# A change to a kernel

A Trainium2 kernel in Tile for eight cores. Each change is traced through the code before it is run; then its result is given, and at the end why.

## The inputs

From the reference program:

~~~python
kernel_name = 'mk_xattn_ffn_d1_seqx_r4_3fc444'
~~~

The reference program's inputs, by name, type and shape, before any split over the cores:

~~~text
x: bfloat16 [128, 128, 256]
ctx_1024: bfloat16 [128, 128, 256]
L0_xattn_Wq: bfloat16 [256, 256]
L0_xattn_Wk: bfloat16 [256, 256]
L0_xattn_Wv: bfloat16 [256, 256]
L0_xattn_lambda_q1: bfloat16 [8]
L0_xattn_lambda_q2: bfloat16 [8]
L0_xattn_lambda_k1: bfloat16 [8]
L0_xattn_lambda_k2: bfloat16 [8]
L0_ffn_gate_w: bfloat16 [16, 256]
L0_ffn_w_gate: bfloat16 [16, 256, 128]
L0_ffn_w_up: bfloat16 [16, 256, 128]
L0_ffn_w_down: bfloat16 [16, 128, 256]
L0_ffn_ws_gate: bfloat16 [256, 128]
L0_ffn_ws_up: bfloat16 [256, 128]
L0_ffn_ws_down: bfloat16 [128, 256]
~~~

## The kernel

This version passes the check below. Parts that the changes do not touch are left out, as marked.

~~~python
from collections import deque
# ... lines 2 to 7 stand in the diff
U32 = mybir.dt.uint32
I32 = mybir.dt.int32
ACT = mybir.ActivationFunctionType
ALU = mybir.AluOpType
AX = mybir.AxisListType
P = 128
NB = 16
# ... lines 15 to 24 stand in the diff
    x_in, ctx_in = ins["x"], ins["ctx_1024"]
# ... lines 26 to 66 stand in the diff
        nc.vector.memset(onesh[:], 1.0)
        ident = cp.tile([P, P], BF, name="ident")
        nc.gpsimd.affine_select(ident[:], ones[:], pattern=[[1, P]], compare_op=ALU.is_equal, fill=0.0, base=0, channel_multiplier=-1)
        identh = cp.tile([P, P], F16, name="identh")
# ... lines 71 to 98 stand in the diff
                for c in range(2):
                    nc.tensor.transpose(pt[:, kk * D + c * P:kk * D + (c + 1) * P], wnat[nm][:, c, kk * P:(kk + 1) * P], ident[:])
# ... lines 101 to 114 stand in the diff
        nm1 = pp.tile([P, NB], F32, name="nm1")
        nm2 = pp.tile([P, NB], F32, name="nm2")
        rs1 = pp.tile([P, NB], F32, name="rs1")
        st2 = pp.tile([P, NB, 6], F32, name="st2")
        mv2 = pp.tile([P, NB, 2], F32, name="mv2")
        ve2 = pp.tile([P, NB], F32, name="ve2")
        rs2 = pp.tile([P, NB], F32, name="rs2")
        Rall = pp.tile([P, NB, 32], F32, name="Rall")
# ... lines 123 to 141 stand in the diff
        live = [0]
        done = [-1]
        tail = [False]
        def acq(n=1):
            while live[0] + n > 3:
                yield
            live[0] += n
        def rel(n=1):
            live[0] -= n
        def rest(n):
            for _ in range(n):
                yield
        def prep(gi):
            grp = GROUPS[gi]
            n = len(grp)
            b0 = grp[0]
            gs = slice(b0, b0 + n)
            for b in grp:
                nc.vector.bn_stats(st1[:, b, :], x_sb[:, b, :])
                nc.vector.bn_aggr(mv1[:, b, :], st1[:, b, :])
                yield
# ... lines 163 to 170 stand in the diff
                for i in range(2):
                    for kk in range(2):
                        nc.tensor.transpose(pt[:, (kk * 2 + i) * P:(kk * 2 + i + 1) * P], ctx_sb[:, b0 + h + i, kk * P:(kk + 1) * P], ident[:])
                yield
                nc.vector.tensor_copy(cT[:, :, h * P:(h + 2) * P], pt[:, 0:512].rearrange("p (k t) -> p k t", k=2))
                rel()
                yield
# ... lines 178 to 184 stand in the diff
            for h in range(0, n, 2):
                yield from acq()
                pt = ms("ptx", F16)
                for i in range(2):
                    for kk in range(2):
                        nc.tensor.transpose(pt[:, (kk * 2 + i) * P:(kk * 2 + i + 1) * P], xns[h + i][:, kk * P:(kk + 1) * P], identh[:])
                yield
                nc.vector.tensor_copy(xT[:, :, h * P:(h + 2) * P], pt[:, 0:512].rearrange("p (k t) -> p k t", k=2))
                rel()
# ... lines 194 to 201 stand in the diff
                    pq = ms("pq")
                    for kk in range(2):
                        nc.tensor.matmul(pq[:, 0:n * P], w[:, kk, c * P:(c + 1) * P], src[:, kk, :], start=(kk == 0), stop=(kk == 1))
                    yield
                    nc.vector.tensor_copy(dst[:, c, :], pq[:, 0:n * P])
                    rel()
                    yield
                if dst is QT:
                    qx = Qx[gi % 2]
                    for j in range(4):
                        nc.sync.dma_start(qx[bass.ds(j, 32, step=4), j, :, 0:n * P], QT[bass.ds(j, 32, step=4), :, :])
            for h in range(0, n, 2):
                yield from acq()
                pv = ms("pv")
                for i in range(2):
                    for kk in range(2):
# ... lines 218 to 224 stand in the diff
                G[b] = (qx, KT, bi)
        cur = {}
# ... lines 227 to 233 stand in the diff
                lo = 32 * (2 * rr + r2)
                nc.tensor.matmul(
                    sc[:, r2, :].rearrange("p (j t) -> p j t", j=4),
                    KT[lo:lo + 32, c, bi * P:(bi + 1) * P],
                    qx[lo:lo + 32, :, c, bi * P:(bi + 1) * P],
                    start=True, stop=True)
            s0 = c * 16 + rr * 8
            nc.scalar.activation(E[:, s0:s0 + 8, :], sc[:].rearrange("p a (j t) -> p (a j) t", t=P), ACT.Exp, scale=0.35355339059327373)
# ... lines 242 to 248 stand in the diff
            for s in range(8 * rr, 8 * rr + 8):
                nc.tensor.matmul(av[:, s, :], E[:, c * 16 + s, :], va[:, c * 8 + s // 2, :], start=True, stop=True)
        def norm(b, c):
            A = cur[b][1]
            av = avt[0]
            cs = slice(c * 16, c * 16 + 16)
            nc.vector.reciprocal(Rall[:, b, cs], av[:, :, 16])
            nc.vector.tensor_tensor(A[:, cs, :], av[:, :, 0:16], Rall[:, b, cs].unsqueeze(2).to_broadcast([P, 16, 16]), ALU.mult)
        posted = [-1]
        def post(b):
# ... lines 259 to 265 stand in the diff
            yield
            yield
            nc.vector.bn_stats(st2[:, b, :], x1[:, b, :])
            nc.vector.bn_aggr(mv2[:, b, :], st2[:, b, :])
            nc.vector.tensor_scalar(ve2[:, b:b + 1], mv2[:, b, 1:2], 1e-5, None, ALU.add)
            yield
            nc.gpsimd.tensor_tensor(rs2[:, b:b + 1], ve2[:, b:b + 1], mh[:, 0:1], ALU.pow)
            yield
            yield
            nc.vector.scalar_tensor_tensor(nm2[:, b:b + 1], mv2[:, b, 0:1], -1.0, rs2[:, b:b + 1], ALU.mult, ALU.mult)
            nc.gpsimd.tensor_scalar(xn2[:, b, :], x1[:, b, :], rs2[:, b:b + 1], nm2[:, b:b + 1], ALU.mult, ALU.add)
            yield
            yield
# ... lines 279 to 298 stand in the diff
                for kk in range(2):
                    nc.tensor.matmul(pl[:, i * NE:(i + 1) * NE], xn2T[:, kk, b * P:(b + 1) * P], gwT[:, kk, :], start=(kk == 0), stop=(kk == 1))
            yield
            nc.vector.tensor_copy(L[:].rearrange("p b e -> p (b e)"), pl[:, 0:nb * NE])
            rel()
            for i in range(nb):
                nc.vector.max(M8[:, i, :], L[:, i, :])
                if i % 3 == 2:
                    yield
            for i in range(nb):
                nc.vector.max_index(I8[:, i, :], M8[:, i, :], L[:, i, :])
                if i % 3 == 2:
                    yield
            If = pp.tile([P, nb, 2], F32, name=f"If{ci}")
            nc.vector.tensor_copy(If[:], I8[:, :, 0:2])
            m1 = pp.tile([P, nb, NE], BF, name=f"m1{ci}")
            m2 = pp.tile([P, nb, NE], BF, name=f"m2{ci}")
            iob = io[:].unsqueeze(1).to_broadcast([P, nb, NE])
            for m, i in ((m1, 0), (m2, 1)):
                nc.vector.tensor_tensor(m[:], iob, If[:, :, i:i + 1].to_broadcast([P, nb, NE]), ALU.is_equal)
            G["m", ci] = (m1, m2)
            sg = pp.tile([P, nb, 2], F32, name=f"sg{ci}")
# ... lines 321 to 323 left out
        def weights(ci):
            sg, M8 = G["w", ci], G["M8", ci]
            nb = len(CHUNKS[ci])
            nc.vector.tensor_scalar(sg[:], M8[:, :, 0:2], -1.0, 80.0, ALU.mult, ALU.min)
            yield
            nc.scalar.activation(sg[:], sg[:], ACT.Exp)
            yield
            nc.vector.tensor_scalar(sg[:], sg[:], 1.0, None, ALU.add)
            nc.vector.reciprocal(sg[:], sg[:])
            sm = pp.tile([P, nb], F32, name=f"sm{ci}")
            nc.vector.tensor_tensor(sm[:], sg[:, :, 0], sg[:, :, 1], ALU.add)
            yield
            nc.vector.tensor_scalar(sm[:], sm[:], 1e-20, None, ALU.add)
            nc.vector.reciprocal(sm[:], sm[:])
            nc.vector.scalar_tensor_tensor(sg[:], sm[:].unsqueeze(2).to_broadcast([P, nb, 2]), 2.5, sg[:], ALU.mult, ALU.mult)
            yield
        def act_h(pg, pu, n, h):
            if tail[0]:
                s = wk.tile([P, 512], BF, tag="sil", name="sil")
                nc.scalar.activation(s[:, 0:n], pg, ACT.Silu)
                yield
                nc.vector.tensor_tensor(h, s[:, 0:n], pu, ALU.mult)
            else:
# ... lines 347 to 353 stand in the diff
            bs = CHUNKS[ci]
            for i in range(0, len(bs), 4):
                n = min(4, len(bs) - i) * P
                t0 = bs[i] * P
                yield from acq(2)
                pg, pu = ms("pg"), ms("pu")
                for pz, z in ((pg, 0), (pu, 1)):
                    for kk in range(2):
                        nc.tensor.matmul(pz[:, 0:n], wgu[z][:, NE, kk, :], xn2T[:, kk, t0:t0 + n], start=(kk == 0), stop=(kk == 1))
                yield
                yield from act_h(pg[:, 0:n], pu[:, 0:n], n, hsh[:, i * P:i * P + n])
                rel(2)
                yield
        TM = 2 * 6 + 15
        xsd, yd = [], []
        for ci in range(2):
            xsd.append(dp.tile([TM * P, D], F16, name=f"xsd{ci}"))
            yd.append(dp.tile([TM * P, D], BF, name=f"yd{ci}"))
        def par(gens, width):
            act = []
            gens = deque(gens)
            while gens or act:
                if gens and len(act) < width:
                    act.append(gens.popleft())
                for g in list(act):
                    if next(g, "end") == "end":
                        act.remove(g)
                yield
        def tiles(ci, t0, n, xs, et, yv):
            yield from acq()
# ... lines 384 to 390 stand in the diff
            rel()
            yield
            yield from acq(2)
            ev = []
            for i in range(n):
                ev.append(nc.values_load(et[0:1, t0 + i:t0 + i + 1], engines=[ET.PE], min_val=0, max_val=NE - 1, skip_runtime_bounds_check_because="clamped to 15 by the min above and a count of true comparisons is never negative"))
            pg, pu = ms("pg"), ms("pu")
            for pz, z in ((pg, 0), (pu, 1)):
                for i in range(n):
                    for kk in range(2):
                        nc.tensor.matmul(pz[:, i * P:(i + 1) * P], wgu[z][:, bass.ds(ev[i], 1), kk, :].rearrange("p a m -> p (a m)"), xsT[:, kk, i * P:(i + 1) * P], start=(kk == 0), stop=(kk == 1))
                yield
            h = wk.tile([P, 512], BF, name="h")
            yield from act_h(pg[:, 0:n * P], pu[:, 0:n * P], n * P, h[:, 0:n * P])
            rel(2)
            yield
            Y = wk.tile([P, 4, D], BF, name="Y")
            for i in range(0, n, 2):
                m = min(2, n - i)
                yield from acq()
                py = ms("py")
                for q in range(m):
                    nc.tensor.matmul(py[:, q * D:(q + 1) * D], h[:, (i + q) * P:(i + q + 1) * P], wd[:, bass.ds(ev[i + q], 1), :].rearrange("p a h -> p (a h)"), start=True, stop=True)
                yield
                nc.scalar.copy(Y[:, i:i + m, :], py[:, 0:m * D].rearrange("p (s d) -> p s d", d=D))
                rel()
            nc.sync.dma_start(yv[:, t0:t0 + n, :], Y[:, 0:n, :])
            yield
        def comb(ci, i, b, slu, hsh):
            sg = G["w", ci]
            Yg = wk.tile([P, 2, D], BF, bufs=4, name="Yg")
            dg = wk.tile([P, 2, P], BF, bufs=4, name="dg")
            for k in range(2):
                nc.gpsimd.indirect_dma_start(Yg[:, k, :], None, yd[ci][:], bass.IndirectOffsetOnAxis(slu[:, k, i:i + 1], 0))
                nc.gpsimd.tensor_scalar(dg[:, k, :], ident[:], sg[:, i, k:k + 1], None, ALU.mult)
                yield
            yield from rest(3 if tail[0] else 6)
            yield from acq()
            po = ms("po")
            nc.tensor.matmul(po[:, 0:D], hsh[:, i * P:(i + 1) * P], wd[:, NE, :], start=True, stop=False)
            for k in range(2):
# ... lines 432 to 446 stand in the diff
            nc.vector.tensor_tensor(M[:], m1[:], m2[:], ALU.add)
            yield
            yield from acq()
            pc = ms("pc", parts=NE)
            for i in range(nb):
                nc.tensor.matmul(pc[:, 0:P], M[:, i, :], ones[:], start=(i == 0), stop=(i == nb - 1))
            yield
            md = pp.tile([NE, P], I32, name=f"md{ci}")
            nc.vector.tensor_scalar(md[:], pc[:, 0:P], 127.0, None, ALU.add)
            rel()
            nc.vector.tensor_scalar(md[:], md[:], -128, None, ALU.bitwise_and)
            nt = pp.tile([NE, P], BF, name=f"nt{ci}")
            nc.vector.tensor_copy(nt[:], md[:])
            yield
            yield from acq(2)
            pr = ms("pr")
            nc.tensor.matmul(pr[:, 0:nb * NE], su[:], M[:].rearrange("p b e -> p (b e)"), start=True, stop=False)
            for i in range(nb - 1):
                nc.tensor.matmul(pr[:, (i + 1) * NE:nb * NE].rearrange("p (b e) -> p b e", e=NE), ones[:], M[:, i:i + 1, :].to_broadcast([P, nb - 1 - i, NE]), start=False, stop=False)
            nc.tensor.matmul(pr[:, 0:nb * NE].rearrange("p (b e) -> p b e", e=NE), nt[:], su[0:NE, 0:NE].unsqueeze(1).to_broadcast([NE, nb, NE]), start=False, stop=True)
            pcum = ms("pcum", parts=NE)
            nc.tensor.matmul(pcum[:, 0:T], lti[:], nt[:, 0:T], start=True, stop=True)
            yield
            prv = pr[:, 0:nb * NE].rearrange("p (b e) -> p b e", e=NE)
            sl = pp.tile([P, 2, nb], F32, name=f"sl{ci}")
            tmps = []
            for k, m in enumerate((m1, m2)):
                tmp = wk.tile([P, 6, NE], F32, name="tmp")
                nc.vector.tensor_tensor(tmp[:, 0:nb, :], m[:], prv, ALU.mult)
                tmps.append(tmp)
            cm = pp.tile([NE, T], BF, name=f"cm{ci}")
            nc.vector.tensor_tensor(cm[:], pcum[:, 0:T], iot[:, 0:T], ALU.is_le)
            rel(2)
            for k in range(2):
                nc.vector.reduce_sum(sl[:, k, :], tmps[k][:, 0:nb, :], axis=AX.X)
            slu = pp.tile([P, 2, nb], U32, name=f"slu{ci}")
            nc.vector.tensor_copy(slu[:], sl[:])
            yield
            yield from acq()
            pe = ms("pe")
            nc.tensor.matmul(pe[0:1, 0:T], ones[0:NE, 0:1], cm[:], start=True, stop=True)
            yield
            et = pp.tile([1, T], I32, name=f"et{ci}")
            nc.vector.tensor_scalar(et[:], pe[0:1, 0:T], 15.0, None, ALU.min)
            rel()
            hsh = pp.tile([P, nb * P], BF, name=f"hsh{ci}")
# ... lines 493 to 507 left out
            yield from par([scat(), rest_of()], 2)
            xs = wk.tile([P, TM, D], F16, bufs=1, tag="xs", name="xs")
            xv = xsd[ci][0:T * P, :].rearrange("(s p) d -> p s d", p=P)
            for lo in range(0, T, 9):
                hi = min(T, lo + 9)
                nc.sync.dma_start(xs[:, lo:hi, :], xv[:, lo:hi, :])
            yield from rest(3 if tail[0] else 6)
            yv = yd[ci][0:T * P, :].rearrange("(s p) d -> p s d", p=P)
            yield from par([tiles(ci, t0, min(4, T - t0), xs, et, yv) for t0 in range(0, T, 4)], 2)
            yield from rest(3 if tail[0] else 6)
            yield from par([comb(ci, i, b, slu, hsh) for i, b in enumerate(bs)], 4)
        def dense(ci):
            bs = CHUNKS[ci]
            nb = len(bs)
            yield from gate(ci)
            yield from weights(ci)
# ... lines 524 to 526 left out
            route = pp.tile([P, nb, NE], BF, name="route")
            r2 = pp.tile([P, nb, NE], BF, name="r2")
            for m, k, d in ((m1, 0, route), (m2, 1, r2)):
                nc.vector.tensor_tensor(d[:], m[:], sg[:, :, k:k + 1].to_broadcast([P, nb, NE]), ALU.mult)
            nc.vector.tensor_tensor(route[:], route[:], r2[:], ALU.add)
            yield from acq()
            prt = ms("prt", BF, parts=NE)
            for i in range(nb):
                nc.tensor.transpose(prt[:, i * P:(i + 1) * P], route[:, i, :], ident[:])
            rT = pp.tile([NE, nb * P], BF, name="rT")
            nc.vector.tensor_copy(rT[:], prt[:, 0:nb * P])
            rel()
            rD = dp.tile([NE, nb * P], BF, name="rD")
            nc.sync.dma_start(rD[:], rT[:])
            rBs = [Qx[(len(GROUPS) + hf) % 2][:].rearrange("p j c t -> p (j c t)").rearrange("p (e t) -> p e t", e=NE) for hf in range(2)]
            for hf in range(2):
                for q in range(2):
                    nc.sync.dma_start(rBs[hf][:, 8 * q:8 * q + 8, :], rD[8 * q:8 * q + 8, hf * 256:(hf + 1) * 256].unsqueeze(0).to_broadcast([P, 8, 256]))
            yield
            plan = [(hf, es_) for hf in range(nb // 2) for es_ in [[NE]] + [[2 * q, 2 * q + 1] for q in range(8)]]
            pos = {}
            def fin_down(hf, es_, h2):
                if es_[0] == NE:
                    pos[hf] = ps_av.tile([P, 2, D], F32, tag="av", name="po")
                po = pos[hf]
                for t in range(2):
                    for q, e in enumerate(es_):
                        nc.tensor.matmul(po[:, t, :], h2[:, q * 256 + t * P:q * 256 + (t + 1) * P], wd[:, e, :], start=(es_[0] == NE and t == 0), stop=(e == NE - 1 and t == 1))
                if es_[-1] == NE - 1:
# ... lines 556 to 561 stand in the diff
                gu = ps_sc.tile([P, 2, 512], F32, tag="sc", name="gu")
                n = len(es_) * 256
                for z in range(2):
                    for q, e in enumerate(es_):
                        for kk in range(2):
                            nc.tensor.matmul(gu[:, z, q * 256:(q + 1) * 256], wgu[z][:, e, kk, :], xn2T[:, kk, t0:t0 + 256], start=(kk == 0), stop=(kk == 1))
                if pend:
                    fin_down(*pend.popleft())
                h2 = wk.tile([P, 512], BF, bufs=3, name="h2")
                s = wk.tile([P, 512], BF, tag="sil", name="sil")
                nc.scalar.activation(s[:, 0:n], gu[:, 0, 0:n], ACT.Silu)
                if es_[0] < NE:
                    hh = wk.tile([P, 512], BF, name="hh")
                    nc.vector.tensor_tensor(hh[:], s[:], gu[:, 1, :], ALU.mult)
                    nc.vector.tensor_tensor(h2[:].rearrange("p (e t) -> p e t", e=2), hh[:].rearrange("p (e t) -> p e t", e=2), rBs[hf][:, es_[0]:es_[0] + 2, :], ALU.mult)
                else:
                    nc.vector.tensor_tensor(h2[:, 0:n], s[:, 0:n], gu[:, 1, 0:n], ALU.mult)
                pend.append((hf, es_, h2))
                yield
            while pend:
                fin_down(*pend.popleft())
        def run(g):
            for _ in g:
                pass
        posts, bg = [], []
        def preps_all():
            for gi in range(1, len(GROUPS)):
                yield from prep(gi)
        pgen = preps_all()
        def rnd():
            for g in list(posts):
                if next(g, "end") == "end":
                    posts.remove(g)
            next(pgen, None)
            if len(GROUPS[cur_g[0]]) == 2:
                next(pgen, None)
            for g in list(bg):
# ... lines 599 to 607 stand in the diff
                rnd()
            for b in grp:
                for c in range(2):
                    for rr in range(2):
                        scores(b, c, rr)
                        rnd()
                        if prev is not None:
                            avs(prev[0], prev[1], rr)
                        rnd()
                        if prev is not None and rr == 1:
                            norm(*prev)
                            if prev[1] == 1:
                                posts.append(post(prev[0]))
                    prev = (b, c)
                for ci, ch in enumerate(CHUNKS[:2]):
                    if b == ch[-1]:
                        bg.append(sparse(ci))
            done[0] = gi
        for rr in range(2):
            avs(prev[0], prev[1], rr)
            rnd()
# ... lines 629 to 639 stand in the diff
~~~

## The check

Each version is built for the chip and then run in the instruction-level simulator with its race detector on. The run must end, and the outputs must be finite and agree with the reference within bounds. A version can fail by a data race, a semaphore race, a deadlock, NaN or inf, wrong values, a read of memory that it has not written, or a refusal by the build. The simulator fills memory that was never written with NaN and refuses most reads of bytes that still belong to an earlier tile. Tile gives a tile its slot at its first write; tiles of one tag take their slots in the order in which the code first writes them, while other ready work may be reordered; a deadlock over slots is found when the kernel is built.

## Change 1, to the kernel above

~~~diff
--- before.py
+++ after.py
@@ -2,6 +2,7 @@
 import concourse.bass as bass
 import concourse.tile as tile
 from concourse import mybir
+from concourse.replica_groups import CoreAddress, get_dma_mask_from_physical, logical_to_physical_core_id
 BF = mybir.dt.bfloat16
 F16 = mybir.dt.float16
 F32 = mybir.dt.float32
@@ -15,10 +16,15 @@
 D = 256
 NE = 16
 GROUPS = [[0, 1], [2, 3], [4, 5, 6, 7], [8, 9, 10, 11], [12, 13, 14, 15]]
+R_LO = 1e-30
 CHUNKS = [list(range(0, 6)), list(range(6, 12)), list(range(12, 16))]
 def input_shard_spec():
     s = ("core_a", "core_b", "hbm")
     return {"x": (s, None, None), "ctx_1024": (s, None, None)}
+def to_rank0(arm):
+    phys = logical_to_physical_core_id(arm.logical - arm.logical % 8, arm.pa.node_id)
+    a = CoreAddress.from_physical(phys)
+    return a.pnc, a.rid, get_dma_mask_from_physical(arm.pa.phys, phys)
 def kernel(tc, ins, outs):
     nc = tc.nc
     out = outs[0]
@@ -26,41 +32,39 @@
     from contextlib import ExitStack
     with ExitStack() as es:
         ET = mybir.EngineType
-        es.enter_context(tc.manual_schedule(engines={ET.PE, ET.Activation, ET.DVE, ET.Pool}))
+        es.enter_context(tc.manual_schedule(engines={ET.PE, ET.Activation, ET.DVE, ET.Pool, ET.SP}))
         cp = es.enter_context(tc.tile_pool(name="const", bufs=1))
         pp = es.enter_context(tc.tile_pool(name="persist", bufs=1))
         wk = es.enter_context(tc.tile_pool(name="work", bufs=2))
+        es_att = ExitStack()
         dp = es.enter_context(tc.tile_pool(name="dram", bufs=1, space=bass.MemoryType.DRAM))
         ps_sc = es.enter_context(tc.tile_pool(name="ps_sc", bufs=2, space=bass.MemoryType.PSUM))
         ps_av = es.enter_context(tc.tile_pool(name="ps_av", bufs=1, space=bass.MemoryType.PSUM))
         ps_ms = es.enter_context(tc.tile_pool(name="ps_ms", bufs=3, space=bass.MemoryType.PSUM))
+        ap_ = es_att.enter_context(tc.tile_pool(name="attn", bufs=1))
+        wa = es_att.enter_context(tc.tile_pool(name="wattn", bufs=2))
         def ms(name, dt=F32, parts=P):
             return ps_ms.tile([parts, 512 if dt == F32 else 1024], dt, tag="ms", name=name)
         x_sb = pp.tile([P, NB, D], BF, name="x_sb")
-        ctx_sb = pp.tile([P, NB, D], BF, name="ctx_sb")
-        wnat = {}
-        for gi, grp in enumerate(GROUPS):
-            lo, hi = grp[0], grp[-1] + 1
-            nc.sync.dma_start(x_sb[:, lo:hi, :], x_in[lo:hi].rearrange("b t d -> t b d"))
-            nc.scalar.dma_start(ctx_sb[:, lo:hi, :], ctx_in[lo:hi].rearrange("b t d -> t b d"))
-            if gi == 0:
-                for nm, q in (("Wq", nc.sync), ("Wk", nc.scalar), ("Wv", nc.sync)):
-                    w = pp.tile([P, 2, D], BF, name="nat" + nm)
-                    q.dma_start(w[:], ins["L0_xattn_" + nm][:, :].rearrange("(c p) i -> p c i", p=P))
-                    wnat[nm] = w
-        lv = pp.tile([P, 4, 8], BF, name="lv")
+        ctx_sb = ap_.tile([P, NB, D], BF, name="ctx_sb")
+        wnat = {nm: ap_.tile([P, 2, D], BF, name="nat" + nm) for nm in ("Wq", "Wk", "Wv")}
+        def ldx(gi, qx_, qc_):
+            lo, hi = GROUPS[gi][0], GROUPS[gi][-1] + 1
+            qx_.dma_start(x_sb[:, lo:hi, :], x_in[lo:hi].rearrange("b t d -> t b d"))
+            qc_.dma_start(ctx_sb[:, lo:hi, :], ctx_in[lo:hi].rearrange("b t d -> t b d"))
+        def ldw(nm, q):
+            q.dma_start(wnat[nm][:], ins["L0_xattn_" + nm][:, :].rearrange("(c p) i -> p c i", p=P))
+        ldx(0, nc.sync, nc.scalar)
+        ldw("Wq", nc.sync)
+        ldw("Wk", nc.scalar)
+        ldw("Wv", nc.sync)
+        lv = ap_.tile([P, 4, 8], BF, name="lv")
         for i, nm in enumerate(("lambda_q1", "lambda_k1", "lambda_q2", "lambda_k2")):
             nc.scalar.dma_start(lv[:, i, :], ins["L0_xattn_" + nm].rearrange("(o n) -> o n", o=1).to_broadcast([P, 8]))
-        gnat = pp.tile([NE, D], BF, name="gnat")
-        nc.sync.dma_start(gnat[:], ins["L0_ffn_gate_w"][:, :])
+        ldx(1, nc.sync, nc.sync)
+        gnat = ap_.tile([NE, D], BF, name="gnat")
         wgu = [cp.tile([P, NE + 1, 2, P], BF, name=f"wgu{z}") for z in range(2)]
         wd = cp.tile([P, NE + 1, D], BF, name="wd")
-        nc.scalar.dma_start(wgu[0][:, 0:NE, :, :], ins["L0_ffn_w_gate"][:, :, :].rearrange("e (c p) m -> p e c m", p=P))
-        nc.sync.dma_start(wgu[1][:, 0:NE, :, :], ins["L0_ffn_w_up"][:, :, :].rearrange("e (c p) m -> p e c m", p=P))
-        nc.scalar.dma_start(wgu[0][:, NE, :, :], ins["L0_ffn_ws_gate"][:, :].rearrange("(c p) m -> p c m", p=P))
-        nc.sync.dma_start(wgu[1][:, NE, :, :], ins["L0_ffn_ws_up"][:, :].rearrange("(c p) m -> p c m", p=P))
-        nc.scalar.dma_start(wd[:, 0:NE, :], ins["L0_ffn_w_down"][:, :, :].rearrange("e m h -> m e h"))
-        nc.sync.dma_start(wd[:, NE, :], ins["L0_ffn_ws_down"][:, :])
         ones = cp.tile([P, P], BF, name="ones")
         nc.vector.memset(ones[:], 1.0)
         onesh = cp.tile([P, P], F16, name="onesh")
@@ -71,28 +75,19 @@
         nc.gpsimd.affine_select(identh[:], onesh[:], pattern=[[1, P]], compare_op=ALU.is_equal, fill=0.0, base=0, channel_multiplier=-1)
         mh = cp.tile([P, 4], F32, name="mh")
         nc.vector.memset(mh[:], -0.5)
-        Qx = []
-        for i in range(2):
-            q = pp.tile([P, 4, 2, 512], BF, name=f"Qx{i}")
-            (nc.vector if i == 0 else nc.gpsimd).memset(q[:], 0.0)
-            Qx.append(q)
-        Va = []
-        for i in range(8):
-            v = pp.tile([P, NE, 17], BF, name=f"Va{i}")
-            nc.gpsimd.memset(v[:], 1.0)
-            Va.append(v)
+        Va = ap_.tile([P, 8, NE, 17], BF, name="Va")
+        nc.vector.memset(Va[:, :, :, 16:17], 1.0)
+        Qx = [pp.tile([P, 4, 2, 512], BF, name=f"Qx{i}") for i in range(2)]
+        nc.vector.memset(Qx[0][:, 0:2], 0.0)
+        nc.gpsimd.memset(Qx[0][:, 2:4], 0.0)
         su = cp.tile([P, P], BF, name="su")
-        nc.gpsimd.affine_select(su[:], ones[:], pattern=[[1, P]], compare_op=ALU.is_gt, fill=0.0, base=0, channel_multiplier=-1)
         lti = cp.tile([NE, NE], BF, name="lti")
-        nc.gpsimd.affine_select(lti[:], ones[0:NE, 0:NE], pattern=[[1, NE]], compare_op=ALU.is_ge, fill=0.0, base=0, channel_multiplier=-1)
         io = cp.tile([P, NE], F32, name="io")
-        nc.gpsimd.iota(io[:], pattern=[[1, NE]], base=0, channel_multiplier=0, allow_small_or_imprecise_dtypes=True)
         iot = cp.tile([NE, 40], F32, name="iot")
-        nc.gpsimd.iota(iot[:], pattern=[[P, 40]], base=0, channel_multiplier=0, allow_small_or_imprecise_dtypes=True)
         zt = cp.tile([P, D], F16, name="zt")
-        nc.vector.memset(zt[:], 0.0)
+        jm = cp.tile([P, 4], F32, name="jm")
         WT = {}
-        for nm in ("Wq", "Wk", "Wv"):
+        def wtrans(nm):
             wt = cp.tile([P, 2, D], BF, name="T" + nm)
             pt = ms("ptw", BF)
             for kk in range(2):
@@ -101,14 +96,46 @@
             if nm == "Wv":
                 nc.vector.tensor_copy(wt[:].rearrange("p k d -> p (k d)"), pt[:, 0:512])
             else:
-                nc.vector.tensor_copy(
+                nc.scalar.copy(
                     wt[:].rearrange("p k (g i j) -> p (k g) i j", i=8, j=4),
                     pt[:, 0:512].rearrange("p (g j i) -> p g i j", i=8, j=4))
             WT[nm] = wt
+        def late_setup():
+            nc.gpsimd.memset(Qx[1][:, 0:2], 0.0)
+            nc.vector.memset(Qx[1][:, 2:4], 0.0)
+            nc.vector.memset(zt[:], 0.0)
+            nc.gpsimd.affine_select(su[:], ones[:], pattern=[[1, P]], compare_op=ALU.is_gt, fill=0.0, base=0, channel_multiplier=-1)
+            yield
+            nc.gpsimd.affine_select(lti[:], ones[0:NE, 0:NE], pattern=[[1, NE]], compare_op=ALU.is_ge, fill=0.0, base=0, channel_multiplier=-1)
+            nc.gpsimd.iota(io[:], pattern=[[1, NE]], base=0, channel_multiplier=0, allow_small_or_imprecise_dtypes=True)
+            nc.gpsimd.iota(iot[:], pattern=[[P, 40]], base=0, channel_multiplier=0, allow_small_or_imprecise_dtypes=True)
+            nc.vector.reduce_sum(jm[:], ident[:].rearrange("p (a j) -> p j a", j=4), axis=AX.X)
+            yield
+        def late_loads():
+            ldx(2, nc.sync, nc.sync)
+            yield from rest(3)
+            nc.sync.dma_start(gnat[:], ins["L0_ffn_gate_w"][:, :])
+            ldx(3, nc.sync, nc.sync)
+            yield from rest(4)
+            ldx(4, nc.sync, nc.sync)
+            for h in range(2):
+                for z, nm in ((0, "w_gate"), (1, "w_up")):
+                    yield from rest(3)
+                    nc.sync.dma_start(wgu[z][:, 8 * h:8 * h + 8, :, :].rearrange("p e c m -> p e (c m)"), ins["L0_ffn_" + nm][8 * h:8 * h + 8].rearrange("e (p c) m -> p e (c m)", c=2))
+                yield from rest(3)
+                nc.sync.dma_start(wd[:, 8 * h:8 * h + 8, :], ins["L0_ffn_w_down"][8 * h:8 * h + 8].rearrange("e m h -> m e h"))
+            yield from rest(2)
+            nc.sync.dma_start(wgu[0][:, NE, :, :].rearrange("p c m -> p (c m)"), ins["L0_ffn_ws_gate"][:, :].rearrange("(p c) m -> p (c m)", c=2))
+            nc.sync.dma_start(wgu[1][:, NE, :, :].rearrange("p c m -> p (c m)"), ins["L0_ffn_ws_up"][:, :].rearrange("(p c) m -> p (c m)", c=2))
+            nc.sync.dma_start(wd[:, NE, :], ins["L0_ffn_ws_down"][:, :])
+            for c2 in range(2):
+                for q in range(3):
+                    yield from rest(3)
+                    nc.sync.dma_start(xsd[c2][9 * P * q:9 * P * (q + 1), :].rearrange("(p s) d -> p s d", p=P), zt[:].unsqueeze(1).to_broadcast([P, 9, D]))
         x1 = pp.tile([P, NB, D], F32, name="x1")
         xn2 = pp.tile([P, NB, D], F16, name="xn2")
         xn2T = pp.tile([P, 2, NB * P], F16, name="xn2T")
-        ob = pp.tile([P, NB, D], BF, name="ob")
+        ob = xn2[:].bitcast(BF)
         st1 = pp.tile([P, NB, 6], F32, name="st1")
         mv1 = pp.tile([P, NB, 2], F32, name="mv1")
         ve1 = pp.tile([P, NB], F32, name="ve1")
@@ -123,19 +150,19 @@
         lamn = cp.tile([P, 1], F32, name="lamn")
         gwT = cp.tile([P, 2, NE], BF, name="gwT")
         def small_setup():
-            lp = pp.tile([P, 2, 8], F32, name="lp")
+            lp = ap_.tile([P, 2, 8], F32, name="lp")
             nc.vector.tensor_mul(lp[:, 0, :], lv[:, 0, :], lv[:, 1, :])
             nc.vector.tensor_mul(lp[:, 1, :], lv[:, 2, :], lv[:, 3, :])
-            ls = pp.tile([P, 2], F32, name="ls")
+            ls = ap_.tile([P, 2], F32, name="ls")
             nc.vector.reduce_sum(ls[:], lp[:], axis=AX.X)
-            le = pp.tile([P, 2], F32, name="le")
+            le = ap_.tile([P, 2], F32, name="le")
             nc.scalar.activation(le[:], ls[:], ACT.Exp)
             nc.vector.tensor_sub(lamn[:], le[:, 1:2], le[:, 0:1])
             nc.vector.tensor_scalar(lamn[:], lamn[:], -0.8, None, ALU.add)
             yield
             pt = ms("ptg", BF)
             for kk in range(2):
-                nc.tensor.transpose(pt[:, kk * NE:(kk + 1) * NE], gnat[:, kk * P:(kk + 1) * P], ident[0:NE, 0:NE])
+                nc.tensor.transpose(pt[:, kk * NE:(kk + 1) * NE], gnat[:].rearrange("p (d two) -> p two d", two=2)[:, kk, :], ident[0:NE, 0:NE])
             nc.vector.tensor_copy(gwT[:], pt[:, 0:2 * NE].rearrange("p (k e) -> p k e", k=2))
             yield
         G = {}
@@ -163,8 +190,8 @@
             nc.vector.tensor_scalar(ve1[:, gs], mv1[:, gs, 1], 1e-5, None, ALU.add)
             nc.gpsimd.tensor_tensor(rs1[:, gs], ve1[:, gs], mh[:, 0:n], ALU.pow)
             yield
-            xT = wk.tile([P, 2, n * P], F16, tag="xT", name="xT")
-            cT = wk.tile([P, 2, n * P], BF, tag="cT", name="cT")
+            xT = wa.tile([P, 2, n * P], F16, bufs=1, tag="xT", name="xT")
+            cT = wa.tile([P, 2, n * P], BF, bufs=1, tag="cT", name="cT")
             for h in range(0, n, 2):
                 yield from acq()
                 pt = ms("ptc", BF)
@@ -178,7 +205,7 @@
             nc.vector.scalar_tensor_tensor(nm1[:, gs], mv1[:, gs, 0], -1.0, rs1[:, gs], ALU.mult, ALU.mult)
             xns = []
             for b in grp:
-                xn = wk.tile([P, D], F16, bufs=4, name="xn")
+                xn = wa.tile([P, D], F16, bufs=4, name="xn")
                 (nc.vector if gi == 0 and b % 2 else nc.gpsimd).tensor_scalar(xn[:], x_sb[:, b, :], rs1[:, b:b + 1], nm1[:, b:b + 1], ALU.mult, ALU.add)
                 xns.append(xn)
                 yield
@@ -194,8 +221,8 @@
                 yield
             while done[0] < gi - 2:
                 yield
-            QT = wk.tile([P, 2, n * P], BF, tag="QT", name="QT")
-            KT = wk.tile([P, 2, n * P], BF, tag="KT", name="KT")
+            QT = wa.tile([P, 2, n * P], BF, tag="QT", name="QT")
+            KT = wa.tile([P, 2, n * P], BF, tag="KT", name="KT")
             for w, src, dst in ((WT["Wq"], xT, QT), (WT["Wk"], cT, KT)):
                 for c in range(2):
                     yield from acq()
@@ -218,7 +245,7 @@
                         nc.tensor.matmul(pv[:, i * D:(i + 1) * D], cT[:, kk, (h + i) * P:(h + i + 1) * P], WT["Wv"][:, kk, :], start=(kk == 0), stop=(kk == 1))
                 yield
                 for i in range(2):
-                    nc.scalar.copy(Va[(b0 + h + i) % 8][:, :, 0:16], pv[:, i * D:(i + 1) * D].rearrange("p (h d) -> p h d", d=16))
+                    nc.scalar.copy(Va[:, (b0 + h + i) % 8, :, 0:16], pv[:, i * D:(i + 1) * D].rearrange("p (h d) -> p h d", d=16))
                 rel()
                 yield
             for bi, b in enumerate(grp):
@@ -227,7 +254,7 @@
         def scores(b, c, rr):
             qx, KT, bi = G[b]
             if c == 0 and rr == 0:
-                cur[b] = (wk.tile([P, 32, P], BF, name="E"), wk.tile([P, 32, 16], F32, name="A"))
+                cur[b] = (wa.tile([P, 32, P], BF, name="E"), wa.tile([P, 32, 16], F32, name="A"))
             E = cur[b][0]
             sc = ps_sc.tile([P, 2, 512], F32, tag="sc", name="sc")
             for r2 in range(2):
@@ -242,7 +269,7 @@
         avt = {}
         def avs(b, c, rr):
             E, A = cur[b]
-            va = Va[b % 8]
+            va = Va[:, b % 8]
             if rr == 0:
                 avt[0] = ps_av.tile([P, 16, 17], F32, tag="av", name="av")
             av = avt[0]
@@ -259,7 +286,7 @@
             A = cur.pop(b)[1]
             Av = A[:].rearrange("p (h two) d -> p h two d", two=2)
             yield
-            t1 = wk.tile([P, 16, 16], F32, name="t1")
+            t1 = wa.tile([P, 16, 16], F32, name="t1")
             nc.vector.scalar_tensor_tensor(t1[:], Av[:, :, 1, :], lamn[:, 0:1], Av[:, :, 0, :], ALU.mult, ALU.add)
             yield
             (nc.vector if tail[0] else nc.gpsimd).tensor_tensor(x1[:, b, :], t1[:].rearrange("p h d -> p (h d)"), x_sb[:, b, :], ALU.add)
@@ -279,20 +306,123 @@
             yield from acq()
             pt = ms("pt2", F16)
             for kk in range(2):
-                nc.tensor.transpose(pt[:, kk * P:(kk + 1) * P], xn2[:, b, kk * P:(kk + 1) * P], identh[:])
+                nc.tensor.transpose(pt[:, kk * P:(kk + 1) * P], xn2[:, b, :].rearrange("p (d two) -> p two d", two=2)[:, kk, :], identh[:])
             yield
             nc.vector.tensor_copy(xn2T[:, :, b * P:(b + 1) * P], pt[:, 0:256].rearrange("p (k t) -> p k t", k=2))
             rel()
             posted[0] = b
             yield
+        def slow_batch(i):
+            one = lambda t: t[:, bass.ds(i, 1), :].rearrange("p a d -> p (a d)")
+            sw = lambda shape, dt, name: wa.tile(shape, dt, bufs=1, name="slow_" + name)
+            xn = sw([P, D], F16, "xn")
+            nc.vector.tensor_scalar(xn[:], one(x_sb), rs1[:, bass.ds(i, 1)], nm1[:, bass.ds(i, 1)], ALU.mult, ALU.add)
+            xTs, cTs = sw([P, 2, P], F16, "xT"), sw([P, 2, P], BF, "cT")
+            for src, dst, dt, idn in ((xn[:], xTs, F16, identh), (one(ctx_sb), cTs, BF, ident)):
+                pt = ms("slow_pt", dt)
+                for kk in range(2):
+                    nc.tensor.transpose(pt[:, kk * P:(kk + 1) * P], src[:, kk * P:(kk + 1) * P], idn[:])
+                nc.vector.tensor_copy(dst[:].rearrange("p k t -> p (k t)"), pt[:, 0:256])
+            QTs, KTs = sw([P, 2, P], BF, "QT"), sw([P, 2, P], BF, "KT")
+            for w, src, dst in ((WT["Wq"], xTs, QTs), (WT["Wk"], cTs, KTs)):
+                for c in range(2):
+                    pq = ms("slow_pq")
+                    for kk in range(2):
+                        nc.tensor.matmul(pq[:, 0:P], w[:, kk, c * P:(c + 1) * P], src[:, kk, :], start=(kk == 0), stop=(kk == 1))
+                    nc.vector.tensor_copy(dst[:, c, :], pq[:, 0:P])
+            pv = ms("slow_pv")
+            for kk in range(2):
+                nc.tensor.matmul(pv[:, 0:D], cTs[:, kk, :], WT["Wv"][:, kk, :], start=(kk == 0), stop=(kk == 1))
+            va = sw([P, NE, 17], BF, "va")
+            nc.vector.memset(va[:], 1.0)
+            nc.vector.tensor_copy(va[:, :, 0:16], pv[:, 0:D].rearrange("p (h d) -> p h d", d=16))
+            qm = sw([P, 4, 2, P], BF, "qm")
+            for j in range(4):
+                nc.vector.tensor_scalar(qm[:, j], QTs[:], jm[:, j:j + 1], None, ALU.mult)
+            A = wk.tile([P, 32, 16], F32, tag="sil", name="slow_A")
+            for c in range(2):
+                for r in range(4):
+                    lo, s0 = 32 * r, c * 16 + r * 4
+                    sc = ms("slow_sc")
+                    for j in range(4):
+                        nc.tensor.matmul(sc[:, j * P:(j + 1) * P], qm[lo:lo + 32, j, c, :], KTs[lo:lo + 32, c, :], start=True, stop=True)
+                    scv = sc[:].rearrange("p (j k) -> p j k", j=4)
+                    mx = sw([P, 4], F32, "mx")
+                    nc.vector.reduce_max(mx[:], scv, axis=AX.X)
+                    df = wk.tile([P, 4, P], F32, tag="sila", bufs=1, name="slow_df")
+                    nc.vector.tensor_tensor(df[:], scv, mx[:].unsqueeze(2).to_broadcast([P, 4, P]), ALU.subtract)
+                    e = sw([P, 4, P], BF, "e")
+                    nc.scalar.activation(e[:], df[:], ACT.Exp, scale=0.35355339059327373)
+                    pt = ms("slow_et", BF)
+                    for j in range(4):
+                        nc.tensor.transpose(pt[:, j * P:(j + 1) * P], e[:, j, :], ident[:])
+                    eT = sw([P, 4, P], BF, "eT")
+                    nc.vector.tensor_copy(eT[:].rearrange("p j t -> p (j t)"), pt[:, 0:512])
+                    av = ms("slow_av")
+                    for j in range(4):
+                        nc.tensor.matmul(av[:, j * 17:(j + 1) * 17], eT[:, j, :], va[:, (s0 + j) // 2, :], start=True, stop=True)
+                    avv = av[:, 0:68].rearrange("p (j d) -> p j d", d=17)
+                    rc = sw([P, 4], F32, "rc")
+                    nc.vector.reciprocal(rc[:], avv[:, :, 16])
+                    nc.vector.tensor_tensor(A[:, s0:s0 + 4, :], avv[:, :, 0:16], rc[:].unsqueeze(2).to_broadcast([P, 4, 16]), ALU.mult)
+            Av = A[:].rearrange("p (h two) d -> p h two d", two=2)
+            t1 = sw([P, 16, 16], F32, "t1")
+            nc.vector.scalar_tensor_tensor(t1[:], Av[:, :, 1, :], lamn[:, 0:1], Av[:, :, 0, :], ALU.mult, ALU.add)
+            xr = sw([P, D], F32, "x1")
+            nc.vector.tensor_tensor(xr[:], t1[:].rearrange("p h d -> p (h d)"), one(x_sb), ALU.add)
+            nc.vector.tensor_copy(one(x1), xr[:])
+            st, mv, sm = sw([P, 6], F32, "st"), sw([P, 2], F32, "mv"), sw([P, 3], F32, "sm")
+            nc.vector.bn_stats(st[:], xr[:])
+            nc.vector.bn_aggr(mv[:], st[:])
+            nc.vector.tensor_scalar(sm[:, 0:1], mv[:, 1:2], 1e-5, None, ALU.add)
+            nc.gpsimd.tensor_tensor(sm[:, 1:2], sm[:, 0:1], mh[:, 0:1], ALU.pow)
+            nc.vector.scalar_tensor_tensor(sm[:, 2:3], mv[:, 0:1], -1.0, sm[:, 1:2], ALU.mult, ALU.mult)
+            xn = sw([P, D], F16, "xn2")
+            nc.vector.tensor_scalar(xn[:], xr[:], sm[:, 1:2], sm[:, 2:3], ALU.mult, ALU.add)
+            nc.vector.tensor_copy(one(xn2), xn[:])
+            pt = ms("slow_p2", F16)
+            for kk in range(2):
+                nc.tensor.transpose(pt[:, kk * P:(kk + 1) * P], xn[:].rearrange("p (d two) -> p two d", two=2)[:, kk, :], identh[:])
+            nc.vector.tensor_copy(xn2T[:, :, bass.ds(i * P, P)], pt[:, 0:256].rearrange("p (k t) -> p k t", k=2))
+        def guard(ci):
+            bs = CHUNKS[ci]
+            b0, nb = bs[0], len(bs)
+            while posted[0] < bs[-1]:
+                yield
+            R = Rall[:, b0:b0 + nb, :].rearrange("p b s -> p (b s)")
+            gd = pp.tile([P, 4], F32, name=f"gd{ci}")
+            okb = pp.tile([P, 1], BF, name=f"okb{ci}")
+            nc.vector.tensor_reduce(gd[:, 0:1], R, axis=AX.X, op=ALU.min)
+            nc.vector.tensor_reduce(gd[:, 1:2], R, axis=AX.X, op=ALU.max)
+            nc.vector.tensor_scalar(gd[:, 2:3], gd[:, 0:1], R_LO, None, ALU.is_ge)
+            nc.vector.tensor_scalar(gd[:, 3:4], gd[:, 1:2], 1e30, None, ALU.is_le)
+            nc.vector.tensor_tensor(okb[:], gd[:, 2:3], gd[:, 3:4], ALU.mult)
+            yield
+            yield from acq()
+            pf = ms("pf")
+            nc.tensor.matmul(pf[0:1, 0:1], okb[:], ones[:, 0:1], start=True, stop=True)
+            yield
+            fl = pp.tile([1, 1], I32, name=f"fl{ci}")
+            nc.vector.tensor_scalar(fl[:], pf[0:1, 0:1], 127.5, None, ALU.is_lt)
+            rel()
+            yield
+            yield from acq(3)
+            fv = nc.values_load(fl[0:1, 0:1], engines=[ET.PE, ET.Activation, ET.DVE, ET.Pool, ET.SP], min_val=0, max_val=1, skip_runtime_bounds_check_because="the result of a comparison is 0 or 1")
+            with tc.If(fv > 0):
+                with tc.For_i(b0, b0 + nb) as i:
+                    slow_batch(i)
+            rel(3)
+            guarded.append(ci)
+            yield
+        guarded = []
+        fin_b = set()
         def gate(ci):
             bs = CHUNKS[ci]
             nb = len(bs)
             L = pp.tile([P, nb, NE], F32, name=f"L{ci}")
             M8 = pp.tile([P, nb, 8], F32, name=f"M8{ci}")
             I8 = pp.tile([P, nb, 8], U32, name=f"I8{ci}")
-            while posted[0] < bs[-1]:
-                yield
+            yield from guard(ci)
             yield from acq()
             pl = ms("pl")
             for i, b in enumerate(bs):
@@ -347,7 +477,7 @@
                 s = wk.tile([P, 512], F32, tag="sil", name="th")
                 nc.scalar.activation(s[:, 0:n], pg, ACT.Tanh, scale=0.5)
                 yield
-                a = wk.tile([P, 512], F32, tag="sila", name="sila")
+                a = wk.tile([P, 512], F32, tag="sila", bufs=1, name="sila")
                 nc.vector.scalar_tensor_tensor(a[:, 0:n], s[:, 0:n], 1.0, pg, ALU.add, ALU.mult)
                 nc.vector.scalar_tensor_tensor(h, a[:, 0:n], 0.5, pu, ALU.mult, ALU.mult)
         def shared(ci, hsh):
@@ -384,7 +514,7 @@
             pt = ms("pxs", F16)
             for i in range(n):
                 for kk in range(2):
-                    nc.tensor.transpose(pt[:, kk * 512 + i * P:kk * 512 + (i + 1) * P], xs[:, t0 + i, kk * P:(kk + 1) * P], identh[:])
+                    nc.tensor.transpose(pt[:, kk * 512 + i * P:kk * 512 + (i + 1) * P], xs[:, t0 + i, :].rearrange("p (d two) -> p two d", two=2)[:, kk, :], identh[:])
             yield
             xsT = wk.tile([P, 2, 512], F16, name="xsT")
             nc.vector.tensor_copy(xsT[:, :, 0:n * P], pt[:].rearrange("p (k t) -> p k t", k=2)[:, :, 0:n * P])
@@ -432,15 +562,13 @@
                 nc.tensor.matmul(po[:, 0:D], dg[:, k, :], Yg[:, k, :], start=False, stop=(k == 1))
             yield
             nc.vector.tensor_tensor(ob[:, b, :], po[:, 0:D], x1[:, b, :], ALU.add)
+            fin_b.add(b)
             rel()
             yield
         def sparse(ci):
             bs = CHUNKS[ci]
             nb = len(bs)
             T = 2 * nb + 15
-            if ci == 0:
-                for c2 in range(2):
-                    nc.sync.dma_start(xsd[c2][:].rearrange("(p s) d -> p s d", p=P), zt[:].unsqueeze(1).to_broadcast([P, TM, D]))
             yield from gate(ci)
             m1, m2 = G["m", ci]
             M = pp.tile([P, nb, NE], BF, name=f"M{ci}")
@@ -556,6 +684,7 @@
                     for t in range(2):
                         b = bs[2 * hf + t]
                         nc.vector.tensor_tensor(ob[:, b, :], po[:, t, :], x1[:, b, :], ALU.add)
+                        fin_b.add(b)
             pend = deque()
             for hf, es_ in plan:
                 t0 = bs[2 * hf] * P
@@ -599,9 +728,18 @@
                 if next(g, "end") == "end":
                     bg.remove(g)
         cur_g = [0]
-        run(prep(0))
-        run(small_setup())
+        rn = [0]
+        warm = ms("warm")
+        for i in range(28):
+            nc.tensor.matmul(warm[:, 0:P], ones[:], ones[:], start=True, stop=True)
+        p0 = prep(0)
+        for _ in range(3):
+            next(p0)
+        for nm in ("Wq", "Wk", "Wv"):
+            wtrans(nm)
+        run(p0)
         prev = None
+        bg += [late_setup(), small_setup(), late_loads()]
         for gi, grp in enumerate(GROUPS):
             cur_g[0] = gi
             while grp[-1] not in G:
@@ -629,11 +767,26 @@
         norm(*prev)
         posts.append(post(prev[0]))
         bg.insert(0, dense(2))
-        while posts or bg:
+        while 2 not in guarded:
             rnd()
-        rcv = dp.tile([P, 8, NB * D], BF, name="rcv")
-        with tc.collective(replica_groups=[list(range(8))], shared_outs=[rcv[:]], sems=1) as cc:
-            (recv,) = cc.sems
-            inc = cc.remote_dma_broadcast_einops(rcv[:], ob[:].rearrange("p b d -> p (b d)"), remote_sem=recv, repeat="R p f -> S p R f")
-            cc.wait_inc(recv, inc, acquire=[rcv[:]])
-        nc.sync.dma_start(out[:, :, :].rearrange("(r b) t d -> t r b d", r=8), rcv[:].rearrange("p r (b d) -> p r b d", d=D))
+        es_att.close()
+        fin = es.enter_context(tc.tile_pool(name="fin", bufs=1))
+        pid0 = nc.sync.partition_id()
+        ov = out[:, :, :].rearrange("(r b) t d -> t r b d", r=8)
+        def send(b0, nb):
+            ev = fin.tile([P, 8, nb, D], BF, name=f"ev{b0}")
+            with tc.collective(replica_groups=[list(range(8))], shared_outs=[ev[:]], sems=1) as cc:
+                for arm in tc.SwitchCoreId([ET.Pool]):
+                    pid, rid, mask = to_rank0(arm)
+                    r = arm.logical % 8
+                    cc.remote_dma(ev[:, r].rearrange("p b d -> p (b d)"), ob[:, b0:b0 + nb, :].rearrange("p b d -> p (b d)"), remote_sem=cc.sems[0], pid=pid, routing_id=rid, dma_engine_mask=mask)
+                    if r == 0:
+                        cc.wait_inc(cc.sems[0], 4 * 16 + 4 * 8, acquire=[ev[:]])
+            with tc.If(pid0 < 1):
+                for i in range(nb):
+                    nc.sync.dma_start(ov[:, :, b0 + i, :], ev[:, :, i, :])
+        pieces = [(0, 6), (6, 6), (12, 2), (14, 2)]
+        while posts or bg or pieces:
+            rnd()
+            while pieces and all(b in fin_b for b in range(pieces[0][0], sum(pieces[0]))):
+                send(*pieces.pop(0))
~~~

### Trace

1. Diff in order.
- Imports and `to_rank0`: core addresses. `R_LO`: a constant.
- `ET.SP` joins the manual schedule. Pools `attn` (bufs=1) and `wattn` (bufs=2) go on the closable stack `es_att`.
- Loads become `ldx`/`ldw`. Groups 0 and 1 and the three attention weights load at once. The loads of `gnat`, `wgu` and `wd` leave the prologue.
- `Va` becomes one tile, the `Qx` memsets are split, and `su`, `lti`, `io`, `iot`, `zt` and `jm` are filled in `late_setup`.
- `wtrans` is now a function. `late_loads` is a generator that holds the deferred DMAs, with `rest(n)` between them.
- `ob` aliases `xn2`. `small_setup` uses `attn` and stride-2 columns of `gnat`.
- `prep`, `scores`, `avs`, `post`: pool renames and `Va` indexing; a stride-2 transpose of `xn2`.
- `slow_batch` and `guard` are new: a values_load, an If and a For_i.
- `tiles`, `comb`, `sparse`, `dense`: stride-2 view, `fin_b`, the zeroing of `xsd` moved.
- Driver: 28 warm-up matmuls, `p0` split around `wtrans`, `bg += [late_setup(), small_setup(), late_loads()]`, four sends to rank 0.

2. Prologue order. Does `wtrans` produce `WT` before `prep(0)` reads it? Three `next(p0)` calls run bn_stats on batch 0, bn_stats on batch 1, then `ve1` and `pow`, each ending in a yield. Then `wtrans("Wq")`, `("Wk")` and `("Wv")` write `WT`. `run(p0)` goes on to the transposes and reaches `WT["Wq"]` afterwards. `wnat` was loaded by `ldw` before that. The `ms` tiles are `warm`, then three `ptw`, over three slots. `warm` has only its own matmuls to finish, and each `ptw` is released after its copy. This order holds.

3. `Va` and `Qx`. `nc.vector.memset(Va[:, :, :, 16:17], 1.0)` writes the ones column, and `nc.scalar.copy(Va[:, (b0 + h + i) % 8, :, 0:16], ...)` fills the other 16, so all 17 columns of each used slot have a writer. `Qx[0]` is memset over j 0:2 and 2:4 before `prep(0)`. `Qx[1]` is memset in the first trip of `late_setup`. Group 1's `prep` needs its two bn_stats trips, the pow trip, transposes and two projections before it issues `nc.sync.dma_start(qx[...])`. The `pgen` step in round 1 covers only the bn_stats of batch 2. The memset is therefore traced first.

4. Deferred constants. `zt` is filled in trip 1 of `late_setup`, and its first reader is the end of `late_loads`, tens of rounds later. `su`, `lti`, `io`, `iot` and `jm` are filled by round 2. Their readers are `gate`, `sparse` and `slow_batch`, which run after chunk 0 is posted, past batch 5. No reader precedes them.

5. `gnat`: who writes it before `small_setup` reads it? Formerly `nc.sync.dma_start(gnat[:], ins["L0_ffn_gate_w"][:, :])` stood in the prologue and `run(small_setup())` came after it. Now the only writer is inside `late_loads`:
`ldx(2, nc.sync, nc.sync)`, `yield from rest(3)`, then `nc.sync.dma_start(gnat[:], ...)`.
`rest(3)` yields three times. The first `next` on `late_loads` issues `ldx(2)` and stops at the first yield. The second and third stop at the other two. The fourth issues the load of `gnat`.

6. When does `small_setup` read it? Its body up to the first yield computes `lp`, `ls`, `le` and `lamn`. After that yield it takes `pt = ms("ptg", BF)` and issues `nc.tensor.transpose(..., gnat[:].rearrange(...)[:, kk, :], ident[0:NE, 0:NE])` for kk = 0, 1. There is no `acq` or wait loop between them. The read therefore falls on its second `next`.

7. Do the two generators advance together? `rnd` does `for g in list(bg): if next(g, "end") == "end": bg.remove(g)`, one step for every member in list order, with nothing that skips one.
- Round 1: late_setup trip 1; small_setup to `lamn`; late_loads issues `ldx(2)`.
- Round 2: late_setup trip 2; small_setup transposes `gnat` and copies into `gwT`; late_loads is inside `rest(3)`.
- Round 3: late_setup and small_setup end; late_loads is at its third rest.
- Round 4: late_loads issues the load of `gnat`.
`cur_g` group size doubles only `pgen`, not `bg`. `run(p0)` does not call `rnd`, so no extra step of `late_loads` comes beforehand; `bg` is filled after it.

8. Could dependency tracking repair that order? The transposes are emitted two rounds before any instruction writes `gnat`. A read-after-write edge goes only from an earlier write; here the later DMA gets at most a write-after-read edge, which keeps it behind the transpose. The transpose is therefore not moved behind the later SP load. The tile also takes its slot at its first write, and at the read there has been none. So `gnat` is read with no data in it. If the read were let through, the bytes would be NaN and would pass into `gwT` and every gate logit.

9. Remaining places. The weight split `(p c)` puts row 2p+c into chunk c, and the views `(d two)` of `xn2`, `xs` and `gnat` pick columns 2d+kk, so the contraction matches. `wgu` and `wd` finish loading in roughly 30 rounds. With eight rounds per batch, the first shared expert comes after batch 5, past round 50. The zeroing of `xsd` covers 3·9·P = 27·P rows, which equals TM·P.

10. `ob` over `xn2`: batch b's `ob` is written in `comb` or `fin_down`, after the transposes and scatter of the same chunk have read `xn2`. Both views name one tile, so the later write is tracked. Each element is 2 bytes in either dtype.

11. Guard and sends. `acq(3)` frees all `ms` slots for `slow_batch`, and `R` is fully written once `posted` reaches the chunk's end. For the sends, the count `4 * 16 + 4 * 8` = 96 rests on per-arm increments that the printed lines do not give. It is left unresolved, and it comes well after round 2 in any case.

12. Weighing. The read of `gnat` in round 2 against its first write in round 4 is certain on every schedule, and precedes the guard, the collective and the output. NaN in the logits would be its consequence, so the read is ranked first. The send's semaphore count is only possible, and later. The forecast is a failure by a read of a tile that nothing has written yet.

Verdict before the run: it reads memory that it has not written, or goes out of bounds (chance of passing: 4 in 100).

### Result

The version produced NaN or inf.

~~~text
concourse.bass_interp.WorkerFailure: Worker process crashed during simulation: 1 (exit code 1), 2 (exit code 1), 3 (exit code 1), 4 (exit code 1), 5 (exit code 1), 6 (exit code 1), 7 (exit code 1), 8 (exit code 1)
Worker 1 raised bass_rust.NonfiniteError: ptg_327 has 4096 nan elements, 100%
(The other workers' errors are in this exception's `raised`, and on stderr.)
~~~

## Trying a fix

Steps 5 to 7 found this fault. `ptg_327` is the tile of `ms("ptg", BF)`, and 4096 is P times 2 * NE, exactly its two transposes of `gnat`, so every one is NaN. The load has to be traced before the second step of `small_setup`; swapping it with `rest(3)` does that.

~~~diff
--- before.py
+++ after.py
@@ -114,6 +114,6 @@
         def late_loads():
             ldx(2, nc.sync, nc.sync)
+            nc.sync.dma_start(gnat[:], ins["L0_ffn_gate_w"][:, :])
             yield from rest(3)
-            nc.sync.dma_start(gnat[:], ins["L0_ffn_gate_w"][:, :])
             ldx(3, nc.sync, nc.sync)
             yield from rest(4)
~~~

The load of `gnat` now falls in round 1 and the transposes in round 2, so a tracked edge makes them wait for it. `ldx(3)` and everything after it keep their rounds, and no space or slot is added. `ptg` is still taken without `acq`, but in round 2 only one `ptc` is live beside it. The main risk is hidden and later: the count of 96 in `send`, which the printed lines cannot confirm, and the guard's dynamic loop. Chance of passing: 77 in 100.

The patched version failed with a semaphore race.

~~~text
concourse.bass_interp.WorkerRaceCondition: Worker process crashed during simulation: 1 (exit code 1), 4 (exit code 1), 7 (exit code 1)
Worker 1 raised bass_rust.SemaphoreRace: core 7 (I-4857) increments semaphore 255:monotonic_255 from 16 to 18 and is ordered neither after Pool (I-3966)'s wait for it >= 16 nor after core 0 (I-3959) (incremented it to 2), core 7 (I-3959) (incremented it to 4), core 6 (I-3959) (incremented it to 6), core 3 (I-3959) (incremented it to 8), core 4 (I-3959) (incremented it to 10), core 1 (I-3959) (incremented it to 12), core 5 (I-3959) (incremented it to 14), core 2 (I-3959) (incremented it to 16), which that wait counted: on hardware it may land first and be what that wait saw instead.
(The other workers' errors are in this exception's `raised`, and on stderr.)
~~~

### A second try, on top of the first

The NaN of `gnat` is gone and a second fault, which it hid, now shows. On worker 1, semaphore 255 gets 2 from each of the 8 cores (I-3959), and Pool (I-3966) waits for 16. These are likely the ready signals of the first collective in `send`. Core 7's I-4857 adds 2 more, likely for the second one. `pieces` calls `send` four times, and each `cc.remote_dma` goes only to rank 0. Nothing comes back to core 7 to show that core 0 has waited, or that the others' signals have landed there; core 7's own count does not order arrivals on core 0. The old kernel had one collective. A return path per piece or a single round of signals would repair it. One piece of NB batches gives the latter, keeps the send to rank 0, and needs no further semaphore or buffer.

~~~diff
--- before.py
+++ after.py
@@ -786,5 +786,5 @@
                 for i in range(nb):
                     nc.sync.dma_start(ov[:, :, b0 + i, :], ev[:, :, i, :])
-        pieces = [(0, 6), (6, 6), (12, 2), (14, 2)]
+        pieces = [(0, NB)]
         while posts or bg or pieces:
             rnd()
~~~

With one collective there is one ready signal per core, so no later increment can stand in for those that the wait of 16 counts. The single `ev` holds 8 * 16 * 256 elements of 2 bytes, 64 KiB per partition, the same total as the four tiles. The new cost is that the send waits for all of `ob`, so the overlap of the pieces is given up. The count of 96 and the placement of `ev` over freed attention space remain the main risks. Chance of passing: 80 in 100.

The patched version passed the check.

The run confirms the early load of `gnat` and the single collective together; the first hunk alone failed, the second was not run alone, and the patched version was not run on a chip. The second fault is cured with more order than needed: the whole of `ob` must be ready before anything is sent, so the overlap of the four sends is given up, while the send to rank 0 alone stays. `small_setup` still takes `ms("ptg", BF)` without `acq`, which is worth mending although round 2 has slots to spare.

## Why change 1 failed

The first fault rests on Tile's tracking: an edge runs to a read only from a write emitted earlier, so a load emitted later cannot feed it. Before the change the load of `gnat` stood in the prologue, ahead of `run(small_setup())`.

The second fault rests on the detector's rule for a wait for at least a count. A one-way send to rank 0 gives the other cores no such order between one collective and the next. One collective in the whole kernel had protected this place, since no second round of increments existed.

A chip would be harmed by the first fault too (not run): `gwT` would be built from whatever bytes lay in SBUF and is never rebuilt, so the gate logits would be wrong. The second could let a wait pass before every core's signal had landed there.

The trace in hindsight. Steps 5 to 8 decided the first fault. Step 12 ranked the read itself first, but the run let the read through and reported NaN in `ptg`, before the logits.

Step 3 is false in "covers only the bn_stats of batch 2": `rnd` steps `pgen` twice while the current group has 2 batches, so round 1 covers batches 2 and 3. The memset of `Qx[1]` still comes first.

Step 10's claim about the scatter rested on left-out lines. Step 11 looked for trouble in the sends at the count of 96. The patched version passed with that count unchanged; the fault there was that `send` opened four collectives in turn, which no step examined.

To carry over. When a load moves from straight-line setup into a generator advanced in rounds, count the yields before the load and before its first reader, and confirm that the load is emitted first. When one collective is split into several that raise the same semaphore, check that each later signal is ordered after the earlier round's wait or after the signals which that wait counts; otherwise it may stand in for one of them.
